# A change to a kernel

A Trainium2 kernel in raw Bass. Each change is traced through the code before it is run; then its result is given, and at the end why.

## The inputs

From the reference program:

~~~python
kernel_name = 'mk_xattn_seq_d4_seqx_r8_04a61a'
~~~

The reference program's inputs, by name, type and shape:

~~~text
x: float32 [16, 128, 256]
ctx_2048: float32 [16, 128, 256]
mask_Bx1x2048_bf1: bool [16, 1, 256]
mask_1x1xSxS2_fc1: float32 [1, 1, 128, 128]
mask_Bx1xSxS2_ff1: float32 [16, 1, 128, 128]
L0_xattn_ln1_scale: float32 [256]
L0_xattn_ln1_offset: float32 [256]
L0_xattn_wq1: float32 [256, 2048]
L0_xattn_bq1: float32 [2048]
L0_xattn_wk1: float32 [256, 2048]
L0_xattn_bk1: float32 [2048]
L0_xattn_wv1: float32 [256, 2048]
L0_xattn_bv1: float32 [2048]
L0_xattn_wo1: float32 [2048, 256]
L0_xattn_bo1: float32 [256]
L0_xattn_bias_k1: float32 [1, 1, 16, 128]
L0_xattn_bias_v1: float32 [1, 1, 16, 128]
L0_xattn_ln2_scale: float32 [256]
L0_xattn_ln2_offset: float32 [256]
L0_xattn_wq2: float32 [256, 2048]
L0_xattn_bq2: float32 [2048]
L0_xattn_wk2: float32 [256, 2048]
L0_xattn_bk2: float32 [2048]
L0_xattn_wv2: float32 [256, 2048]
L0_xattn_bv2: float32 [2048]
L0_xattn_wo2: float32 [2048, 256]
L0_xattn_bo2: float32 [256]
L0_xattn_bias_k2: float32 [1, 1, 16, 128]
L0_xattn_bias_v2: float32 [1, 1, 16, 128]
L0_xattn_ln_mlp_scale: float32 [256]
L0_xattn_ln_mlp_offset: float32 [256]
L0_xattn_w_fc1: float32 [256, 1024]
L0_xattn_b_fc1: float32 [1024]
L0_xattn_w_fc2: float32 [1024, 256]
L0_xattn_b_fc2: float32 [256]
L1_xattn_Wq: float32 [128, 128]
L1_xattn_bq: float32 [128]
L1_xattn_Wk: float32 [128, 128]
L1_xattn_bk: float32 [128]
L1_xattn_Wv: float32 [128, 128]
L1_xattn_bv: float32 [128]
L2_xattn_ln1_s: float32 [256]
L2_xattn_ln1_b: float32 [256]
L2_xattn_w_qkv: float32 [256, 768]
L2_xattn_b_qkv: float32 [768]
L2_xattn_w_ao: float32 [256, 256]
L2_xattn_b_ao: float32 [256]
L2_xattn_ln2_s: float32 [256]
L2_xattn_ln2_b: float32 [256]
L2_xattn_w_q: float32 [256, 256]
L2_xattn_b_q: float32 [256]
L2_xattn_w_kv: float32 [256, 512]
L2_xattn_b_kv: float32 [512]
L2_xattn_w_co: float32 [256, 256]
L2_xattn_b_co: float32 [256]
L2_xattn_ln3_s: float32 [256]
L2_xattn_ln3_b: float32 [256]
L2_xattn_w1: float32 [256, 1024]
L2_xattn_b1: float32 [1024]
L2_xattn_w2: float32 [1024, 256]
L2_xattn_b2: float32 [256]
L3_xattn_Wq: float32 [128, 128]
L3_xattn_Wk: float32 [128, 128]
L3_xattn_Wv: float32 [128, 128]
L3_xattn_Wo: float32 [128, 128]
L3_xattn_ln_q_g: float32 [128]
L3_xattn_ln_q_b: float32 [128]
L3_xattn_ln_kv_g: float32 [128]
L3_xattn_ln_kv_b: float32 [128]
L3_xattn_ffn_ln_g: float32 [128]
L3_xattn_ffn_ln_b: float32 [128]
L3_xattn_W1: float32 [128, 256]
L3_xattn_b1: float32 [256]
L3_xattn_W2: float32 [256, 128]
L3_xattn_b2: float32 [128]
~~~

## The kernel

This version passes the check below. Parts that the changes do not touch are left out, as marked.

~~~python
from contextlib import ExitStack
import numpy as np
import concourse.bass as bass
from concourse import mybir
from concourse.alu_op_type import AluOpType as ALU
F32 = mybir.dt.float32
F32R = mybir.dt.float32r
I32 = mybir.dt.int32
U8 = mybir.dt.uint8
ACT = mybir.ActivationFunctionType
X_AXIS = mybir.AxisListType.X
P = 128
B = 16
D = 256
# ... lines 15 to 19 left out
GROUP = 4
GROUPS = B // GROUP
# ... lines 22 to 27 left out
SLOTS = 2
ROUNDS = B // SLOTS
HN = 16
# ... lines 31 to 33 left out
PACK = 4
PACKS = HN // PACK
STEPS = HN // PACK
QUAD = P // PACK
UNITS = D // P
SHIFT = 3 * QUAD
HALF_HEADS = HN // 2
ds = bass.ds
class Statistics:
    def __init__(self, sums, mean_var, rstd, shifted, work):
        self.sums, self.mean_var, self.rstd, self.shifted, self.work = sums, mean_var, rstd, shifted, work
class FeedForward:
    def __init__(self, sem):
        self.chain = sem("ff_chain")
# ... lines 48 to 50 left out
        self.up_ready = sem("ff_up_ready")
        self.hidden_ready = sem("ff_hidden_ready")
        self.down_ready = sem("ff_down_ready")
        self.x_added = sem("ff_x_added")
class FeedForward3:
    def __init__(self, sem):
        self.chain = sem("ff3_chain")
# ... lines 58 to 62 left out
        self.up_ready = sem("ff3_up_ready")
        self.hidden_ready = sem("ff3_hidden_ready")
        self.down_ready = sem("ff3_down_ready")
class Masked:
    def __init__(self, sem, name):
# ... lines 68 to 94 left out
        self.x_added = sem(f"{name}_x_added")
class Packed:
    def __init__(self, sem, name):
# ... lines 98 to 102 left out
        self.q_projected = sem(f"{name}_q_projected")
# ... lines 104 to 118 left out
        self.shifted = sem(f"{name}_shifted")
# ... lines 120 to 123 left out
        self.heads_taken = sem(f"{name}_heads_taken")
        self.result = sem(f"{name}_result")
        self.x_added = sem(f"{name}_x_added")
class Schedule:
    def __init__(self, turned, q, q_side, k, v):
# ... lines 129 to 134 stand in the diff
MAXIMA_TURNED = (11, 3)
class Chain:
    def __init__(self, engine, sem, base=0):
        self.engine, self.sem, self.base, self.steps = engine, sem, base, 0
    def mark(self, instruction):
        self.steps += 1
        instruction.then_inc(self.sem, 1)
    def join(self):
        self.engine.wait_ge(self.sem, self.base + self.steps)
    def link(self, instruction):
        self.mark(instruction)
        self.join()
NEWTON = 3 * 3
def inverse_root(dve, chain, out, var, shifted, work, guess=True, newton=range(NEWTON)):
# ... lines 149 to 161 left out
    for k, row in enumerate(rows):
# ... lines 163 to 181 left out
    last = PAIRS * GROUPS
# ... lines 183 to 206 left out
def program(nc, t, out, outer):
    def sem(name):
        return outer.enter_context(nc.semaphore(name))
    def sbuf(scope, name, shape, dtype=F32):
        return scope.enter_context(nc.sbuf_tensor(name, shape, dtype))
    bank = [outer.enter_context(nc.psum_tensor(f"bank{k}", [P, BANK], F32)) for k in range(8)]
# ... lines 213 to 216 left out
    stats = Statistics(
        sums=sbuf(outer, "stat_sums", [P, 4, 6]), mean_var=sbuf(outer, "mean_var", [P, 4, 2]),
        rstd=sbuf(outer, "rstd", [P, 4]), shifted=sbuf(outer, "stat_shifted", [P, 4]),
        work=sbuf(outer, "stat_work", [P, 4]))
# ... lines 221 to 229 left out
    hidden = sbuf(outer, "hidden", [P, F0 // P, SLOTS * P])
# ... lines 231 to 256 left out
    with ExitStack() as scope1:
        head_of_8 = sbuf(scope1, "head_of_8", [P, HN])
        head_of_16 = sbuf(scope1, "head_of_16", [P, HN // 2])
        vn = [sbuf(scope1, f"vn{u}", [P, UNITS, HN, QUAD]) for u in range(SLOTS)]
        cn = [sbuf(scope1, f"cn{u}", [P, D]) for u in range(SLOTS)]
        maxima = [sbuf(scope1, f"maxima{u}", [P, HN, UNITS]) for u in range(SLOTS)]
        max_high = [sbuf(scope1, f"max_high{k}", [HALF_HEADS * UNITS, P], F32R) for k in range(2)]
        max_low = [sbuf(scope1, f"max_low{k}", [HALF_HEADS * UNITS, P], F32R) for k in range(2)]
# ... lines 265 to 270 stand in the diff
        heads_t = [sbuf(scope1, f"heads_t{u}", [P, D]) for u in range(SLOTS)]
        part_of_head = sbuf(scope1, "part_of_head", [P, PACK])
        wq_packed = sbuf(scope1, "wq_packed", [P, PACKS, PACK, QUAD])
        wk_packed = sbuf(scope1, "wk_packed", [P, PACKS, PACK, QUAD])
        q_packed = [sbuf(scope1, f"q_packed{u}", [P, PACKS, D], F32R) for u in range(SLOTS)]
        k_packed = [sbuf(scope1, f"k_packed{u}", [P, PACKS, D], F32R) for u in range(SLOTS)]
        keys_in = [sbuf(scope1, f"keys_in{u}", [P, D]) for u in range(SLOTS)]
        sums_copy = sbuf(scope1, "sums_copy", [P, PACKS, D])
        wv1 = sbuf(scope1, "wv1", [P, P])
        bias1 = sbuf(scope1, "bias1", [P, 2, PACKS])
        bq1 = sbuf(scope1, "bq1", [P, PACKS])
        bv1 = sbuf(scope1, "bv1", [P, 1, P])
        mask_keys = sbuf(scope1, "mask_keys", [P, B, 2])
        valid = sbuf(scope1, "valid", [P, B])
        key_mean = sbuf(scope1, "key_mean", [P, 1])
# ... lines 286 to 291 stand in the diff
        self_mask = sbuf(scope1, "self_mask", [P, 2, P])
        positions = sbuf(scope1, "positions", [P, D])
        w3 = sbuf(scope1, "w3", [P, 4, P])
        ln3 = sbuf(scope1, "ln3", [P, 6])
        w3_up = sbuf(scope1, "w3_up", [P, D])
# ... lines 297 to 299 left out
        with ExitStack() as scope_raw:
            w_rows1 = sbuf(scope_raw, "w_rows1", [P, 3, P])
            mask_own_bytes = sbuf(scope_raw, "mask_own_bytes", [B, D], U8)
            mask_own = sbuf(scope_raw, "mask_own", [B, D])
            mask_bytes = sbuf(scope_raw, "mask_bytes", [P, B, D], U8)
# ... lines 305 to 308 left out
        with ExitStack() as scope_spread:
            q_spread = [sbuf(scope_spread, f"q_spread{u}", [P, HN, D], F32R) for u in range(SLOTS)]
            with ExitStack() as scope_early:
                mask_rows = sbuf(scope_early, "mask_rows", [P, B, D])
                mean_t = sbuf(scope_early, "mean_t", [P, B, D])
                std_t = sbuf(scope_early, "std_t", [P, B, D])
# ... lines 315 to 363 left out
    x_added = sem("x_added")
    later_loaded = sem("later_loaded")
    weights2_loaded = sem("weights2_loaded")
    attention2_loaded = sem("attention2_loaded")
    masks_ready = sem("masks_ready")
# ... lines 369 to 374 stand in the diff
    ff = FeedForward(sem)
    ff3 = FeedForward3(sem)
    pk = Packed(sem, "pk")
    n2 = Masked(sem, "n2")
    pk.placed = sem("pk_placed")
# ... lines 380 to 403 left out
    for k, name in enumerate(norms):
        part = ("_scale", "_offset") if name.startswith("L0") else ("_s", "_b")
# ... lines 406 to 411 left out
    def rows(name):
        return t[name].rearrange("(c p) n -> p c n", p=P)
    def row(name):
# ... lines 415 to 437 left out
    later_count = 16 * len(later_loads)
# ... lines 439 to 448 left out
    def _(pe):
# ... lines 450 to 480 left out
        def pairs(layer):
# ... lines 482 to 484 left out
            def project(gg, k, pair, piece):
                kind, half = piece // 2, piece % 2
# ... lines 487 to 563 left out
        def feed_forward(which, weights_loaded):
# ... lines 565 to 590 left out
            first = ROUNDS * which
# ... lines 592 to 597 left out
        def packed_window(third, prepare, finish, values, at):
            s = pk
            def window(b, u, core, carry, following, ahead, further, next_turn, ahead_turn):
# ... lines 601 to 629 left out
                for j in range(HN):
                    if core:
# ... lines 632 to 637 left out
                        last.then_inc(s.shifted, 1)
                    if following:
                        if j % HALF_HEADS == 0:
                            pe.wait_ge(s.k_low, 2 * (n + 1) + j // HALF_HEADS + 1)
                        if j % SPREAD == 0:
                            pe.wait_ge(s.spread, HN // SPREAD * (n + 1) + j // SPREAD + 1)
# ... lines 644 to 649 left out
                    if j % PACK == 1 and (j > 1 and core or j == 1 and carry):
# ... lines 651 to 654 left out
                        pe.wait_ge(s.exp_ready, HN * n + j - 1)
# ... lines 656 to 667 left out
                    if core and j == MAXIMA_TURNED[1]:
                        if carry:
                            pe.wait_ge(s.sums_copied, PACKS * n)
# ... lines 671 to 677 left out
                    if following and j == MAXIMA_TURNED[0]:
                        if core:
                            pe.wait_ge(s.sums_copied, PACKS * n + 2)
                        turn_maxima(n + 1, 0, maxima[1 - u])
                    if ahead and j == at.q[0]:
                        if third and carry:
                            pe.wait_ge(s.x_added, n)
# ... lines 685 to 691 left out
                    if ahead and j == at.q[1]:
                        if third:
                            pe.wait_ge(s.k_low, 2 * (n + 2) + 1)
                        elif carry:
                            pe.wait_ge(s.x_added, n)
# ... lines 697 to 710 left out
                    if ahead and j == at.k[0]:
# ... lines 712 to 714 left out
                        elif not third:
                            pe.wait_ge(s.q_low, 2 * (n + 2) + 1)
                        project("k", 0, 0)
                    if ahead and j == at.k[1]:
                        pe.wait_ge(s.q_low, 2 * (n + 2) + (1 if third else 2))
                        project("k", 1, 1)
            over_steps(pe, window)
        def layer1():
            s = pk
            pe.wait_ge(later_loaded, later_count)
            pe.wait_ge(masks_ready, 1)
            for k in range(3):
                pe.transpose(bank[0][:, k * P:(k + 1) * P], w_rows1[:, k, :], ident[:, :])
            for c in range(2):
# ... lines 729 to 734 stand in the diff
                if j == 9:
                    pe.wait_ge(s.heads_taken, UNITS * n)
                    for m in range(2):
                        for unit in range(UNITS):
                            last = pe.transpose(side[1][:, (2 * m + unit) * P:(2 * m + unit + 1) * P],
# ... lines 740 to 742 left out
        def layer2(cross):
            s = n2
            pe.wait_ge(attention2_loaded, loads2_count)
            def window(b, u, core, carry, following, ahead, further, next_turn, ahead_turn):
# ... lines 747 to 892 left out
    def _(act):
# ... lines 894 to 898 left out
        def split_normed(layer, g):
# ... lines 900 to 904 left out
            for c in range(DC):
                act.wait_ge(normed_turned, DC * r + c + 1)
                after(act, normed_low_ready, DC * (r - 1) + c + 1)
                act.activation(normed[:, c, :], bank[4 + 2 * (g % 2) + c][:, :], ACT.Identity, bias=norm_offset[:, layer, c:c + 1],
                               scale=norm_scale[:, layer, c:c + 1]).then_inc(normed_ready, 1)
# ... lines 910 to 954 left out
        def feed_forward(which, norm, function):
            s = ff
            def scale(r):
                act.wait_ge(s.turned, r + 1)
                for c in range(DC):
                    act.activation(hidden_in[:, c, :], bank[0][:, c * D:(c + 1) * D], ACT.Identity, bias=norm_offset[:, norm, c:c + 1],
                                   scale=norm_scale[:, norm, c:c + 1]).then_inc(s.in_ready, 1)
            def gelus(r, more):
                for f in range(F0 // P):
                    act.wait_ge(s.up_ready, F0 // P // 2 * r + f // 2 + 1)
# ... lines 965 to 968 left out
            first = ROUNDS * which
# ... lines 970 to 973 left out
        def packed_window(third, prepare, finish, q_bias, k_bias, at):
            s = pk
            def high(name, m, half, slot):
# ... lines 977 to 979 left out
                act.wait_ge(projected, 2 * m + half + 1)
# ... lines 981 to 989 left out
            def window(b, u, core, carry, following, ahead, further, next_turn, ahead_turn):
                n = b + B * third
                for j in range(HN):
                    if following and j == 0:
                        high("k", n + 1, 1, 1 - u)
                    if j % PACK == 2 and (j > 2 and core or j == 2 and carry):
                        g = (j - 6) // PACK if j > 2 else PACKS - 1
                        act.wait_ge(s.sums, PACKS * n + j // PACK)
# ... lines 998 to 1002 left out
                    if core:
                        act.wait_ge(s.shifted, HN * n + j + 1)
# ... lines 1005 to 1011 left out
                    if ahead and j == at.q[1] + 1:
                        high("q", n + 2, 1, u)
                    if ahead and j == at.k[0] + 1:
                        high("k", n + 2, 0, u)
            over_steps(act, window)
        def layer1():
# ... lines 1018 to 1021 left out
            def finish(b, n, j):
                if j == 10:
                    act.wait_ge(s.result, n)
                    act.sem_inc(idle, 1)
                    act.activation(mean_t[:, ds(b - 1, 1), :].rearrange("p a d -> p (a d)"), side[1][:, 0:D], ACT.Copy)
# ... lines 1027 to 1034 stand in the diff
            def window(b, u, core, carry, following, ahead, further, next_turn, ahead_turn):
                n = b + B * cross
                for j in range(STEPS):
                    g = STEPS * n + j
                    turns = j >= 2 and core or j < 2 and carry
                    if following and j == 1:
                        act.wait_ge(s.projected, n + 2)
                        for c in range(DC):
                            act.activation(qn[1 - u][:, c * P:(c + 1) * P], aux[1][:, c * P:(c + 1) * P], ACT.Identity,
                                           bias=b_q2[:, cross, c:c + 1], scale=SCALE2)
# ... lines 1045 to 1055 left out
                    if j >= 1 and core or j == 0 and carry:
                        act.wait_ge(s.max_ready, g)
                        k = (j - 1) % 2
                        for h in range(PACK):
                            part = slice(h * P, (h + 1) * P)
# ... lines 1061 to 1074 left out
        def layer3():
            s = pk
            def prepare(b, u, j):
                if j == 10:
# ... lines 1079 to 1082 left out
                    act.activation(keys_in[u][:, :], side[0][:, D:2 * D], ACT.Identity,
                                   bias=ln3[:, 3:4], scale=ln3[:, 2:3]).then_inc(s.in_ready, 1)
# ... lines 1085 to 1089 left out
        def feed_forward3():
            s = ff3
            def copy(i):
                after(act, s.turned, i)
                act.sem_inc(idle, 1)
                act.activation(rows3[:, :, :], x[:, ds(SLOTS * i, SLOTS), :], ACT.Copy).then_inc(s.x_copied, 1)
            def hidden_layer(i, more):
# ... lines 1097 to 1099 left out
                act.activation(hidden3_in[:, :], bank[1][:, :], ACT.Identity, bias=ln3[:, 5:6], scale=ln3[:, 4:5]).then_inc(s.in_ready, 1)
                for f in range(2):
                    act.wait_ge(s.up_ready, 2 * i + f + 1)
                    act.activation(hidden3[:, f, :], bank[2 + f][:, :], ACT.Gelu, bias=b3_up[:, f:f + 1]).then_inc(s.hidden_ready, 1)
            act.wait_ge(pk.x_added, 2 * B)
# ... lines 1105 to 1119 left out
    def _(dve):
        def spread_over(tile, shape, axis):
            return tile.unsqueeze(axis).broadcast_to(shape)
        def split_context(g):
            tok = slice(g * TOK, (g + 1) * TOK)
            for c in range(DC):
                dve.wait_ge(ctx_high_ready, DC * g + c + 1)
                dve.tensor_tensor(ctx_low[:, c, tok], bank[2 * (g % 2) + c][:, :], ctx_high[:, c, tok].bitcast(F32),
                                  ALU.subtract).then_inc(ctx_low_ready, 1)
# ... lines 1129 to 1179 left out
        def pairs(layer):
# ... lines 1181 to 1190 left out
            def window(g, k, pair, core, carry, following):
                gg = g + PAIRS * GROUPS * layer
                for b in range(GROUP):
# ... lines 1194 to 1217 left out
                    if b == 3 and core or b == 1 and carry:
                        done = 2 * gg + b // 2
                        n, half = (k if b == 3 else k - 1) % GROUPS, 1 - b // 2
                        rows = x[:, GROUP * n + 2 * half:GROUP * n + 2 * half + 2, :]
                        dve.wait_ge(out_ready, done)
                        dve.wait_ge(x_added, done - 8 + ADD_CREDIT)
                        dve.tensor_tensor(rows, rows, out_bank[:, :].rearrange("p (b d) -> p b d", b=2), ALU.add).then_inc(x_added, 1)
# ... lines 1225 to 1229 left out
            dve.wait_ge(x_added, 8 * PAIRS * (layer + 1) + ADD_CREDIT)
        def feed_forward(which, bias):
            s = ff
            steps = NORM_TWO + 1
            first = ROUNDS * which
# ... lines 1235 to 1243 left out
            def add(i):
                dve.wait_ge(s.down_ready, first + i + 1)
                both = x[:, ds(SLOTS * i, SLOTS), :]
                dve.tensor_tensor(both, both, bank[5][:, :].rearrange("p (u d) -> p u d", u=SLOTS), ALU.add)\
                   .then_inc(s.x_added, 1)
# ... lines 1249 to 1253 left out
            dve.wait_ge(s.x_added, first + ROUNDS)
# ... lines 1255 to 1262 left out
        def packed_window(third, prepare, finish, values, q_bias, k_bias, at):
            s = pk
            def low(name, m, half, slot):
                high, target, bias, quad, ready = ((s.q_high, q_packed[slot], q_bias, 2, s.q_low) if name == "q" else
                                                   (s.k_high, k_packed[slot], k_bias, 1, s.k_low))
                dve.wait_ge(high, 2 * m + half + 1)
                rows = slice(quad * QUAD, (quad + 1) * QUAD)
# ... lines 1270 to 1279 left out
            def split_maxima(m, half, early):
                k = 2 * m + half + 1
                turned = spare[0:HALF_HEADS * UNITS, half * P:(half + 1) * P]
                if early:
                    dve.wait_ge(s.max_turned, k)
                    dve.tensor_copy(max_high[half][:, :], turned).then_inc(s.max_high, 1)
                else:
                    dve.wait_ge(s.max_high, k)
                    dve.tensor_tensor(max_low[half][:, :], turned, max_high[half][:, :].bitcast(F32), ALU.subtract).then_inc(s.max_low, 1)
            def window(b, u, core, carry, following, ahead, further, next_turn, ahead_turn):
                n = b + B * third
                for j in range(HN):
# ... lines 1292 to 1301 left out
                    if following:
                        dve.wait_ge(s.scores, HN * (n + 1) + j + 1)
                        dve.tensor_reduce(maxima[1 - u][:, j, :],
                                          head_scores[packed_scores(1 - u, j)][:, :].rearrange("p (a k) -> p a k", a=UNITS),
                                          X_AXIS, ALU.max, negate=True).then_inc(s.max_ready, 1)
# ... lines 1307 to 1312 left out
                    if carry:
                        finish(b, n, j, False)
                    if ahead:
                        prepare(b + 2, n + 2, u, j, ahead_turn, following, False)
                    if ahead and j == at.q[0] + 2:
# ... lines 1318 to 1323 stand in the diff
                        low("k", n + 2, 0, u)
            over_steps(dve, window)
        def layer1():
# ... lines 1327 to 1355 stand in the diff
                    return
                chain = Chain(dve, s.prep_chain[0], KEYS * n)
                mask = mask_rows[:, ds(b, 1), :].rearrange("p a d -> p (a d)")
                source = cn[u][:, :]
                if j == 2:
# ... lines 1361 to 1363 left out
                    chain.mark(dve.tensor_tensor(scratch1[:, :], source, mask, ALU.mult))
                elif j == 3:
                    chain.steps = 1
                    chain.join()
                    chain.mark(dve.tensor_reduce(key_mean[:, :], scratch1[:, :], X_AXIS, ALU.add))
                elif j == 4:
# ... lines 1370 to 1376 left out
                else:
                    chain.steps = 4
                    chain.join()
                    dve.tensor_scalar(keys_in[u][:, :], scratch1[:, :], key_mean[:, 0:1], None, ALU.add).then_inc(s.in_ready, 1)
            def values_of(b, n, u, step):
                chain = Chain(dve, s.values_chain, VALUES * n)
                v = scratch_values[:, :].rearrange("p (c d) -> p c d", c=2)
                if step == 1:
# ... lines 1385 to 1387 left out
                    dve.tensor_tensor(v, side[0][:, 0:D].rearrange("p (c d) -> p c d", c=2),
                                      bv1[:, :, :].broadcast_to([P, 2, P]), ALU.add).then_inc(s.v_taken, 1)
                if step in (2, 3):
# ... lines 1391 to 1396 left out
                    ins = dve.tensor_scalar(vn[u][:, c, :, 16], ones[:, :], valid_key, None, ALU.mult)
                    if c:
                        ins.then_inc(s.v_ready, 1)
# ... lines 1400 to 1402 left out
            def moments(b, n, j, early):
# ... lines 1404 to 1406 left out
                chain = Chain(dve, s.heads_chain[0], HEADS * (n - 1))
                sums = side[unit][:, :].rearrange("p (h e) -> p h e", h=HN)
                mean, square = heads_out[unit][:, 0:P], heads_out[unit][:, P:2 * P]
                chain.steps = 4 * unit + (0, 1, 2, 4)[2 * (j % 2) + (not early)]
                if j % 2 == 0 and early:
                    dve.wait_ge(s.sums_turned, UNITS * (n - 1) + unit + 1)
                    chain.mark(dve.reciprocal(inverse[:, unit, :].unsqueeze(2), sums[:, :, 16:17]))
                elif j % 2 == 0:
                    chain.join()
                    chain.mark(weighted(unit, mean, sums[:, :, 0:8]))
                elif early:
                    chain.join()
                    chain.mark(weighted(unit, square, sums[:, :, 8:16]))
                    chain.mark(dve.tensor_tensor(scratch_heads[unit], mean, mean, ALU.mult))
                else:
# ... lines 1422 to 1449 stand in the diff
                chain = setup
                for u in range(SLOTS):
                    chain.mark(dve.memset(vn[u][:, 0, :, 16], 1.0))
                chain.join()
            NORM = 1 + 1 + 11 + 1
            def norm_row(n, b, u, j):
                chain = Chain(dve, s.norm_chain, NORM * n)
                row = x[:, ds(b, 1), :].rearrange("p a d -> p (a d)")
                if j == 0:
                    chain.mark(dve.bn_stats(stats.sums[:, 0, :], row))
                    chain.join()
                    dve.sem_inc(idle, 1)
                    chain.mark(dve.bn_aggr(stats.mean_var[:, 0, :], stats.sums[:, 0, :]))
                    chain.join()
                elif j == 1:
# ... lines 1465 to 1472 left out
            def window(b, u, core, carry, following, ahead, further, next_turn, ahead_turn):
                n = b + B * cross
                mask = cross_mask[u] if cross else self_mask
                for j in range(STEPS):
                    g = STEPS * n + j
                    if j >= 1 and core or j == 0 and carry:
                        k = (j - 1) % 2
                        dve.wait_ge(s.mask_added, g)
                        dve.tensor_reduce(neg_max[k][:, 0:PACK], scores_masked[k][:, :].rearrange("p (h k) -> p h k", h=PACK),
                                          X_AXIS, ALU.max, negate=True).then_inc(s.max_ready, 1)
                    if core:
# ... lines 1484 to 1486 left out
                        dve.tensor_tensor(scores_masked[j % 2][:, :].rearrange("p (h k) -> p h k", h=PACK),
                                          score_bank[j % 2][:, :].rearrange("p (h k) -> p h k", h=PACK),
                                          mask[:, 0:1, :].broadcast_to(wide), ALU.mult).then_inc(s.masked, 1)
                    if ahead:
                        norm_row(n + 2, b + 2, u, j)
                    if following and j == 2:
                        dve.wait_ge(s.values, n + 2)
                        after(dve, s.sums, STEPS * n)
                        dve.tensor_tensor(vn[1 - u][:, 0, :, 0:16], aux[0][:, 0:D].rearrange("p (h e) -> p h e", h=HN),
                                          b_v2[:, cross, :].rearrange("p (h e) -> p h e", h=HN), ALU.add).then_inc(s.v_ready, 1)
# ... lines 1497 to 1506 left out
                    if carry and j == 3:
                        dve.wait_ge(s.result, n)
                        row = x[:, ds(b - 1, 1), :].rearrange("p a d -> p (a d)")
                        dve.tensor_tensor(row, row, aux[2][:, D:2 * D], ALU.add).then_inc(s.x_added, 1)
            over_steps(dve, window)
            dve.wait_ge(s.x_added, B * (1 + cross))
        def norm_columns(chain, tiles, outs, sem_ready):
            row_statistics(dve, chain, tiles, stats, idle)
            for k, (tile, target) in enumerate(zip(tiles, outs)):
                ins = dve.tensor_scalar(target, tile, stats.mean_var[:, k, 0:1], stats.rstd[:, k:k + 1], ALU.subtract, ALU.mult)
                if k < len(tiles) - 1:
                    chain.mark(ins)
            ins.then_inc(sem_ready, 1)
            chain.join()
        def layer3():
# ... lines 1522 to 1534 left out
            def inputs_of(b, n, u, j, turn, following, early):
# ... lines 1536 to 1549 left out
                elif j in (7, 8) and not early:
# ... lines 1551 to 1553 left out
                    for k in (2 * (j - 7), 2 * (j - 7) + 1):
                        ins = dve.tensor_scalar(targets[k], tiles[k], stats.mean_var[:, k, 0:1], stats.rstd[:, k:k + 1],
# ... lines 1556 to 1558 left out
                        else:
                            ins.then_inc(s.rows_normed, 1)
            def values_of(b, n, u, step):
# ... lines 1562 to 1564 left out
                dve.tensor_copy(vn[u][:, :, :, 0:8], side[1][:, 0:D].rearrange("p (c h e) -> p c h e", c=2, h=HN)).then_inc(s.v_ready, 1)
            def heads_of(b, n, j, early):
# ... lines 1567 to 1574 left out
                elif j == 10 and not early:
                    dve.wait_ge(s.result, n)
                    row = x[:, ds(b - 1, 1), :].rearrange("p a d -> p (a d)")
                    dve.tensor_tensor(row, row, side[1][:, 0:D], ALU.add).then_inc(s.x_added, 1)
            packed_window(1, inputs_of, heads_of, values_of, None, None, SCHEDULE3)
            dve.wait_ge(s.x_added, 2 * B)
        def feed_forward3():
# ... lines 1582 to 1592 left out
            def add(i):
                dve.wait_ge(s.down_ready, i + 1)
                dve.wait_ge(out_stored, 16 * (i + 1))
                dve.scalar_tensor_tensor(result[:, :, :], bank[4][:, :].rearrange("p (u d) -> p u d", u=SLOTS), b3_down[:, 0:1],
                                         x[:, ds(SLOTS * i, SLOTS), :], ALU.add, ALU.add).then_inc(result_ready, 1)
# ... lines 1598 to 1603 left out
        dve.sem_inc(x_added, ADD_CREDIT)
# ... lines 1605 to 1616 left out
    def _(pool):
# ... lines 1618 to 1620 left out
        chain = Chain(pool, ident_ready)
        chain.link(pool.memset(zero[:, :], 0.0))
        chain.link(pool.memset(ident[:, :], 0.0))
        chain.link(pool.affine_select(out=ident[:, :], in_=ident[:, :], compare_op=ALU.not_equal, fill=1.0, base=0,
                                      pattern=[[-1, P]], channel_multiplier=1))
        pool.sem_inc(weights_split, 1)
        steps = 9
        for layer in range(2):
            with pool.Fori(0, PAIRS // 2) as i:
                for slot in range(2):
# ... lines 1631 to 1634 left out
                    pool.wait_ge(x_added, 8 * (p - 1) + ADD_CREDIT)
                    chain.mark(copy(columns[slot][:, :, :], pair_columns[:, :, :]))
                    for kind in range(4):
                        chain.link(copy(wh[:, kind, :], pair_weights[:, kind, :]))
                        chain.mark(pool.tensor_tensor(wl[:, kind, :], pair_weights[:, kind, :], wh[:, kind, :].bitcast(F32),
                                                      ALU.subtract))
                    chain.join()
                    pool.tensor_tensor(value_bias[slot][:, 0, :], pair_rows[:, 0, :], pair_rows[:, 1, :], ALU.subtract)\
                        .then_inc(weights_split, 1)
        pool.wait_ge(x_added, 8 * 2 * PAIRS + ADD_CREDIT)
        for size, target in ((8, head_of_8), (16, head_of_16)):
            n = P // size
            chain = Chain(pool, head_steps, 3 * (size // 16))
            chain.link(pool.memset(target[:, :], 1.0))
            chain.link(pool.affine_select(out=target[:, :], in_=target[:, :], compare_op=ALU.is_ge, fill=0.0, base=0,
# ... lines 1650 to 1655 stand in the diff
                pool.wait_ge(s.loaded[slot], 16 * (ROUNDS + turn + 1))
                pool.sem_inc(idle, 1)
                pool.tensor_tensor(placed_packed[:, 0, :], x[:, ds(m, 1), :].rearrange("p a d -> p (a d)"),
                                   positions[:, :], ALU.add).then_inc(s.placed, 1)
                pool.tensor_tensor(placed_packed[:, 1, :], cn[slot][:, :], positions[:, :], ALU.add).then_inc(s.placed, 1)
            if third:
                place(0, 0, 0)
            def inverse_roots(m):
                chain = Chain(pool, s.rstd_ready, RSTD_STEPS * m)
                rstd, shifted, work = stats.rstd[:, :], stats.shifted[:, :], stats.work[:, :]
                def step(instruction):
                    chain.link(instruction)
# ... lines 1668 to 1677 left out
            def window(b, u, core, carry, following, ahead, further, next_turn, ahead_turn):
                n = b + B * third
                def spread(m, slot, pack):
                    pool.wait_ge(s.q_low, 2 * m + pack // 2 + 1)
                    for first in range(PACK * pack, PACK * (pack + 1), SPREAD):
                        heads = slice(first - PACK * pack, first - PACK * pack + SPREAD)
                        wide = [P, SPREAD, D]
                        pool.tensor_tensor(q_spread[slot][:, first:first + SPREAD, :],
                                           q_packed[slot][:, pack:pack + 1, :].bitcast(F32).broadcast_to(wide),
                                           part_of_head[:, heads].unsqueeze(2).broadcast_to(wide), ALU.mult).then_inc(s.spread, 1)
                def spread_ahead(packs):
                    for pack in packs:
                        if core:
                            pool.wait_ge(s.shifted, HN * n + PACK * (pack + 1))
                        spread(n + 2, u, pack)
                if third:
                    if following:
                        if carry:
                            pool.wait_ge(s.shifted, HN * n)
                        spread(n + 1, 1 - u, 2)
                    if ahead:
                        inverse_roots(b + 2)
                    if following:
                        spread(n + 1, 1 - u, 3)
                    if further:
                        pool.wait_ge(s.turned, b + 3)
# ... lines 1704 to 1711 stand in the diff
            def window(b, u, core, carry, following, ahead, further, next_turn, ahead_turn):
                n = b + B * cross
                mask = cross_mask[u] if cross else self_mask
                wide = [P, PACK, P]
                def spread(m):
                    c, first = m // 2, PACK * m % 8
                    pool.tensor_tensor(km[1 - u][:, m * BANK:(m + 1) * BANK].rearrange("p (h k) -> p h k", h=PACK),
                                       kn[1 - u][:, c * P:(c + 1) * P].unsqueeze(1).broadcast_to(wide),
                                       head_of_16[:, first:first + PACK].unsqueeze(2).broadcast_to(wide), ALU.mult)\
                        .then_inc(s.spread, 1)
                for j in range(STEPS):
                    if core:
                        pool.wait_ge(s.masked, STEPS * n + j + 1)
                        scores = scores_masked[j % 2][:, :].rearrange("p (h k) -> p h k", h=PACK)
                        pool.tensor_tensor(scores, scores, mask[:, 1:2, :].broadcast_to(wide), ALU.add).then_inc(s.mask_added, 1)
                    if following and j == 1:
                        pool.wait_ge(s.qk_ready, n + 2)
                        spread(0)
                    elif following and j == 2:
                        spread(1)
                        spread(2)
# ... lines 1733 to 1738 stand in the diff
        pool.wait_ge(ff.x_added, 2 * ROUNDS)
        spread_queries(1)
    @block.sync
    def _(sp):
        def load_pair(layer, p, q):
            k = str(layer + 1)
            sp.wait_ge(weights_split, p + 1)
            cols = ds(q * D, D)
            for m, name in enumerate("qkv"):
                sp.dma_start(pair_weights[:, m, :].rearrange("p (c n) -> p c n", c=DC),
                             rows(f"L0_xattn_w{name}{k}")[:, :, cols]).then_inc(pair_loaded, 16)
            sp.dma_start(pair_weights[:, 3, :].rearrange("p (h n) -> p h n", h=2),
                         rows(f"L0_xattn_wo{k}")[:, ds(q * 2, 2), :]).then_inc(pair_loaded, 16)
            for m, name in enumerate(("bq", "bk")):
# ... lines 1753 to 1763 left out
        def load_x(g):
            part = slice(GROUP * g, GROUP * (g + 1))
            sp.dma_start(x[:, part, :], t["x"][part].rearrange("b p d -> p b d")).then_inc(x_loaded[g], 16)
# ... lines 1767 to 1781 left out
        for layer in range(2):
            with sp.Fori(0, PAIRS) as q:
                load_pair(layer, PAIRS * layer + q, q)
            if layer == 0:
                sp.dma_start(w_up[:, :, :], rows("L0_xattn_w_fc1")).then_inc(weights0_loaded, 16)
                sp.dma_start(w_down[:, :, :], rows("L0_xattn_w_fc2")).then_inc(weights0_loaded, 16)
        sp.wait_ge(x_added, 8 * 2 * PAIRS + ADD_CREDIT)
        sp.wait_ge(weights_split, 2 * PAIRS + 1)
        for target, source in later_loads:
            sp.dma_start(target, source, allow_slow_non_contiguous=True).then_inc(later_loaded, 16)
        def load_rows(sem, u, b):
            sp.dma_start(cn[u][:, :], ctx[ds(b, 1)].rearrange("a p d -> p (a d)")).then_inc(sem, 16)
        def attend(third, free):
            s = pk
            def move_maxima(n, half, slot):
                sp.wait_ge(s.max_low, 2 * n + half + 1)
# ... lines 1798 to 1833 left out
        sp.dma_start(w_up[:, :, :], rows("L2_xattn_w1")).then_inc(weights2_loaded, 16)
        sp.dma_start(w_down[:, :, :], rows("L2_xattn_w2")).then_inc(weights2_loaded, 16)
# ... lines 1836 to 1870 left out
~~~

## The check

Each version is built for the chip and then run in the instruction-level simulator with its race detector on. The run must end, and the outputs must be finite and agree with the reference within bounds. A version can fail by a data race, a semaphore race, a deadlock, NaN or inf, wrong values, a read of memory that it has not written, or a refusal by the build. The simulator fills memory that was never written with NaN and refuses most reads of bytes that still belong to an earlier tile.

## Change 1, to the kernel above

~~~diff
--- before.py
+++ after.py
@@ -129,6 +129,7 @@
         self.turned, self.q, self.q_side, self.k, self.v = turned, q, q_side, k, v
 SCHEDULE1 = Schedule(turned=(3, 3), q=(6, 11), q_side=(0, 1), k=(12, 15), v=9)
 SCHEDULE3 = Schedule(turned=(3, 5), q=(12, 14), q_side=(1, 0), k=(11, 15), v=7)
+STD_PARTS = 4
 PREP3 = 4 + 4 + 3
 RSTD_STEPS = 2 + 3 * 4
 SPREAD = 2
@@ -265,6 +266,7 @@
         neg_max = [sbuf(scope1, f"neg_max{k}", [P, 4]) for k in range(2)]
         probs = [sbuf(scope1, f"probs{k}", [P, BANK]) for k in range(2)]
         probs_t = [sbuf(scope1, f"probs_t{k}", [P, BANK]) for k in range(8)]
+        all_ones = probs[0][:, 0:P]
         ones = sbuf(scope1, "ones", [P, HN])
         inverse = sbuf(scope1, "inverse", [P, 2, HN])
         heads_out = [sbuf(scope1, f"heads_out{k}", [P, D]) for k in range(2)]
@@ -286,6 +288,8 @@
         scratch1 = sbuf(scope1, "scratch1", [P, D])
         scratch_values = sbuf(scope1, "scratch_values", [P, D])
         row_sums = sbuf(scope1, "row_sums", [P, 6, B])
+        x_stats = sbuf(scope1, "x_stats", [P, B, 6])
+        x_moments = sbuf(scope1, "x_moments", [P, B, 2])
         b_qk2 = sbuf(scope1, "b_qk2", [P, 2, 2, DC])
         b_q2 = sbuf(scope1, "b_q2", [P, 2, DC])
         b_v2 = sbuf(scope1, "b_v2", [P, 2, D])
@@ -369,6 +373,9 @@
     masks_turned = sem("masks_turned")
     head_steps = sem("head_steps")
     setup_chain = sem("setup_chain")
+    x_masked = sem("x_masked")
+    moments_masked = sem("moments_masked")
+    x_measured = sem("x_measured")
     std_ready = sem("std_ready")
     out_stored = sem("out_stored")
     result_ready = sem("result_ready")
@@ -729,6 +736,9 @@
                 last = pe.transpose(bank[1][:, c * B:(c + 1) * B], mask_own[:, c * P:(c + 1) * P], ident[0:B, 0:B])
             last.then_inc(masks_turned, 1)
             pe.wait_ge(packed_ready, 1)
+            for c in range(2):
+                last = pe.matmul(bank[1][:, 0:B], all_ones, mask_keys[:, :, c], start=c == 0, stop=c == 1)
+            last.then_inc(masks_turned, 1)
             def prepare(b, n, j, core, following, ahead):
                 pass
             def finish(n, j, core, following):
@@ -1027,8 +1037,10 @@
                     act.activation(std_t[:, ds(b - 1, 1), :].rearrange("p a d -> p (a d)"), side[1][:, D:2 * D], ACT.Relu)\
                        .then_inc(s.x_added, 1)
             packed_window(0, prepare, finish, bq1, bias1[:, 1, :], SCHEDULE1)
-            act.wait_ge(s.x_added, B)
-            act.activation(std_t[:, :, :], std_t[:, :, :], ACT.Sqrt).then_inc(std_ready, 1)
+            for part in range(STD_PARTS):
+                first, end = (B * k // STD_PARTS for k in (part, part + 1))
+                act.wait_ge(moments_masked, end)
+                act.activation(std_t[:, first:end, :], std_t[:, first:end, :], ACT.Sqrt).then_inc(std_ready, 1)
         def layer2(cross):
             s = n2
             norm = 3 + cross
@@ -1318,6 +1330,10 @@
                         low("q", n + 2, 0, u)
                     if ahead and j == at.q[1] + 2:
                         low("q", n + 2, 1, u)
+                    if following and not third and j == HN - 1:
+                        dve.wait_ge(x_masked, b + 2)
+                        dve.bn_stats(x_stats[:, ds(b + 1, 1), :].rearrange("p a k -> p (a k)"),
+                                     x[:, ds(b + 1, 1), :].rearrange("p a d -> p (a d)")).then_inc(x_measured, 1)
                     if following and j == at.q[1] + 2 - HN:
                         low("q", n + 1, 1, 1 - u)
                     if ahead and j == at.k[0] + 2:
@@ -1327,29 +1343,22 @@
             s = pk
             dve.wait_ge(later_loaded, later_count)
             chain = setup
-            chain.mark(dve.tensor_copy(mask_own[:, :], mask_own_bytes[:, :]))
-            chain.mark(dve.memset(ones[:, :], 1.0))
-            for u in range(SLOTS):
-                chain.mark(dve.memset(vn[u][:, :, :, :], 0.0))
-                chain.mark(dve.memset(q_packed[u][SHIFT:P, :, :].bitcast(F32), 0.0))
-                chain.mark(dve.memset(k_packed[u][SHIFT:P, :, :].bitcast(F32), 1.0))
             chain.mark(dve.tensor_scalar(bq1[:, :], bias1[:, 0, :], SCALE1, None, ALU.mult))
             chain.mark(dve.tensor_scalar(b_q2[:, :, :], b_qk2[:, :, 0, :], SCALE2, None, ALU.mult))
             chain.mark(dve.tensor_scalar(self_mask[:, 1, :], self_mask[:, 0, :], NEG_BIG, -NEG_BIG, ALU.mult, ALU.add))
-            chain.join()
-            dve.tensor_copy(mask_rows[:, :, :], mask_bytes[:, :, :]).then_inc(masks_ready, 1)
+            dve.wait_ge(head_steps, 6)
+            chain.mark(dve.tensor_reduce(part_of_head[:, :], head_of_8[:, 0:3 * PACK].rearrange("p (a h) -> p h a", a=3),
+                                         X_AXIS, ALU.add))
             dve.wait_ge(masks_ready, 1)
-            chain.link(dve.tensor_reduce(valid[:, :], mask_rows[:, :, :], X_AXIS, ALU.add))
-            chain.link(dve.reciprocal(valid[:, :], valid[:, :]))
             dve.wait_ge(masks_turned, 1)
             pack_weights(chain, bank[0][:, 0:P], bank[0][:, P:2 * P])
             chain.mark(dve.tensor_copy(wv1[:, :], bank[0][:, 2 * P:3 * P]))
             chain.mark(dve.tensor_copy(mask_keys[:, :, :].rearrange("p b c -> p c b"),
                                        bank[1][:, 0:2 * B].rearrange("p (c b) -> p c b", c=2)))
-            dve.wait_ge(head_steps, 6)
-            chain.link(dve.tensor_reduce(part_of_head[:, :], head_of_8[:, 0:3 * PACK].rearrange("p (a h) -> p h a", a=3),
-                                         X_AXIS, ALU.add))
+            chain.join()
             dve.sem_inc(packed_ready, 1)
+            dve.wait_ge(masks_turned, 2)
+            chain.link(dve.reciprocal(valid[:, :], bank[1][:, 0:B]))
             KEYS, VALUES, HEADS = 4, 5, 8
             def keys_of(b, n, u, j, turn, following, early):
                 if early or j not in (2, 3, 4, 9, 10):
@@ -1422,28 +1431,32 @@
                     chain.join()
                     dve.tensor_tensor(square, square, scratch_heads[unit], ALU.subtract).then_inc(s.heads_taken, 1)
             packed_window(0, keys_of, moments, values_of, bq1, bias1[:, 1, :], SCHEDULE1)
-            dve.wait_ge(s.x_added, B)
             chain = setup
-            n, mean, var, rstd, shifted, work = (row_sums[:, k, :] for k in range(6))
-            chain.link(dve.tensor_tensor(x[:, :, :], x[:, :, :], mask_rows[:, :, :], ALU.mult))
-            for half in range(2):
-                part = slice(half * B // 2, (half + 1) * B // 2)
-                chain.link(dve.tensor_tensor(hidden[:, :, :], x[:, part, :], x[:, part, :], ALU.mult))
-                chain.link(dve.tensor_reduce(var[:, part], hidden[:, :, :], X_AXIS, ALU.add))
-            chain.link(dve.tensor_reduce(mean, x[:, :, :], X_AXIS, ALU.add))
-            chain.link(dve.tensor_tensor(mean, mean, valid[:, :], ALU.mult))
-            chain.mark(dve.tensor_tensor(n, mean, mean, ALU.mult))
-            chain.link(dve.tensor_tensor(var, var, valid[:, :], ALU.mult))
-            chain.link(dve.tensor_tensor(var, var, n, ALU.subtract))
+            scale, mean, var, rstd, shifted, work = (row_sums[:, k, :] for k in range(6))
+            dve.wait_ge(x_measured, B)
+            for b in range(B):
+                chain.mark(dve.bn_aggr(x_moments[:, b, :], x_stats[:, b, :]))
+            chain.join()
+            chain.mark(dve.tensor_scalar(scale, valid[:, :], float(D), None, ALU.mult))
+            chain.link(dve.tensor_tensor(var, x_moments[:, :, 0], x_moments[:, :, 0], ALU.mult))
+            chain.link(dve.tensor_tensor(var, var, x_moments[:, :, 1], ALU.add))
+            chain.mark(dve.tensor_tensor(mean, x_moments[:, :, 0], scale, ALU.mult))
+            chain.link(dve.tensor_tensor(var, var, scale, ALU.mult))
+            chain.link(dve.tensor_tensor(work, mean, mean, ALU.mult))
+            chain.link(dve.tensor_tensor(var, var, work, ALU.subtract))
             chain.link(dve.tensor_scalar(var, var, 0.0, None, ALU.max))
             inverse_root(dve, chain, rstd, var, shifted, work)
-            for b in range(B):
-                chain.mark(dve.tensor_scalar(x[:, b, :], x[:, b, :], mean[:, b:b + 1], rstd[:, b:b + 1], ALU.subtract, ALU.mult))
+            for part in range(STD_PARTS):
+                dve.wait_ge(std_ready, part + 1)
+                rows = range(part * B // STD_PARTS, (part + 1) * B // STD_PARTS)
+                for b in rows:
+                    chain.mark(dve.scalar_tensor_tensor(x[:, b, :], x[:, b, :], mean[:, b:b + 1], std_t[:, b, :],
+                                                        ALU.subtract, ALU.mult))
+                chain.join()
+                for b in rows:
+                    chain.mark(dve.scalar_tensor_tensor(x[:, b, :], x[:, b, :], rstd[:, b:b + 1], mean_t[:, b, :],
+                                                        ALU.mult, ALU.add))
             chain.join()
-            dve.wait_ge(std_ready, 1)
-            chain.link(dve.tensor_tensor(x[:, :, :], x[:, :, :], std_t[:, :, :], ALU.mult))
-            chain.link(dve.tensor_tensor(x[:, :, :], x[:, :, :], mean_t[:, :, :], ALU.add))
-            chain.link(dve.tensor_tensor(x[:, :, :], x[:, :, :], mask_rows[:, :, :], ALU.mult))
         def layer2(cross):
             s = n2
             if not cross:
@@ -1650,6 +1663,19 @@
                                           pattern=[[-size, n]], channel_multiplier=1))
             chain.link(pool.affine_select(out=target[:, :], in_=target[:, :], compare_op=ALU.is_ge, fill=0.0, base=size - 1,
                                           pattern=[[size, n]], channel_multiplier=-1))
+        def constants1():
+            pool.wait_ge(later_loaded, later_count)
+            pool.wait_ge(ff.up_ready, 1)
+            chain = Chain(pool, head_steps, 6)
+            chain.link(pool.memset(ones[:, :], 1.0))
+            chain.link(pool.memset(all_ones, 1.0))
+            for u in range(SLOTS):
+                chain.link(pool.memset(vn[u][:, :, :, :], 0.0))
+                chain.link(pool.memset(q_packed[u][SHIFT:P, :, :].bitcast(F32), 0.0))
+                chain.link(pool.memset(k_packed[u][SHIFT:P, :, :].bitcast(F32), 1.0))
+            chain.link(pool.tensor_copy(mask_own[:, :], mask_own_bytes[:, :]))
+            pool.tensor_copy(mask_rows[:, :, :], mask_bytes[:, :, :]).then_inc(masks_ready, 1)
+            pool.wait_ge(masks_ready, 1)
         def spread_queries(third):
             s = pk
             def place(m, slot, turn):
@@ -1704,8 +1730,20 @@
                         place(b + 3, 1 - u, ahead_turn + u)
                     if ahead:
                         spread_ahead((0, 1))
-                elif ahead:
-                    spread_ahead(range(PACKS))
+                else:
+                    if following:
+                        pool.wait_ge(s.q_projected, 2 * (n + 2))
+                        row = x[:, ds(b + 1, 1), :].rearrange("p a d -> p (a d)")
+                        pool.tensor_tensor(row, row, mask_rows[:, ds(b + 1, 1), :].rearrange("p a d -> p (a d)"), ALU.mult)\
+                            .then_inc(x_masked, 1)
+                    if ahead:
+                        spread_ahead(range(PACKS))
+                    if carry:
+                        pool.wait_ge(s.x_added, n)
+                        for k, moment in enumerate((mean_t, std_t)):
+                            row = moment[:, ds(b - 1, 1), :].rearrange("p a d -> p (a d)")
+                            ins = pool.tensor_tensor(row, row, mask_rows[:, ds(b - 1, 1), :].rearrange("p a d -> p (a d)"), ALU.mult)
+                        ins.then_inc(moments_masked, 1)
             over_steps(pool, window)
         def layer2(cross):
             s = n2
@@ -1733,6 +1771,7 @@
                     elif following and j == 3:
                         spread(3)
             over_steps(pool, window)
+        constants1()
         spread_queries(0)
         layer2(0)
         layer2(1)
~~~

### Trace

1. The hunks in order.
- A constant `STD_PARTS = 4`.
- `all_ones = probs[0][:, 0:P]`, an alias of the first 512 bytes per partition of `probs[0]`.
- `x_stats` [P,16,6] and `x_moments` [P,16,2], 384 + 128 bytes per partition.
- Semaphores `x_masked`, `moments_masked`, `x_measured`.
- PE layer1: two accumulating matmuls into `bank[1][:, 0:16]`, then a second `masks_turned`.
- ACT layer1: one Sqrt becomes four, gated by `moments_masked`.
- DVE packed window: `bn_stats` of one x row at j = 15.
- DVE layer1 setup: memsets and mask copies leave, `part_of_head` moves up, `valid` comes from `bank[1]`.
- DVE layer1 tail: statistics from `x_moments`, final scaling in four parts.
- Pool: new `constants1`, and masking of x, `mean_t` and `std_t` in the third == 0 window.
- The call `constants1()` before `spread_queries(0)`.

2. Who writes the removed constants now, and before which read?
- Pool links memsets of `ones`, `all_ones`, both `vn`, both `q_packed[96:128]` and both `k_packed[96:128]`, then links the copy of `mask_own`.
- It then copies `mask_rows` with `masks_ready` += 1. Each link joins, so `masks_ready` = 1 means all of these have landed.
- DVE executes `dve.wait_ge(masks_ready, 1)` before any use of `vn`, `ones` or `mask_rows`. PE waits `masks_ready` before transposing `mask_own`.
- `all_ones` reaches PE the same way. ACT writes `q_packed` only after PE's projections, which stand behind both waits.
- Pool's operands are all SBUF, and a memset or cast copy is an operation the engine has.

3. Does sharing `head_steps` confuse a wait?
- Size 8 uses base 0 and three links; size 16 uses base 3*(16//16) = 3 and three more. `constants1` starts at base 6, with links to 7, 8, then six for the slots, then `mask_own`: final value 15.
- DVE waits for 6, and both `head_of_*` are finished at 6. All increments come from one engine, each joined before the next. `part_of_head` reads `head_of_8` after that wait.

4. Can `constants1` hang or start too early?
- It waits `later_loaded`, whose DMAs SP issues after `x_added` and `weights_split` reach `2 * PAIRS + 1`. Pool raised `weights_split` that far before reaching this code.
- `ff.up_ready` comes from PE in the first feed-forward, and nothing printed makes that need Pool's later work.
- Early overwriting of older scopes: `x_added` at its final attention value and a started feed-forward precede every write.

5. Aliased space: `scope_raw` closes before `scope_spread` opens, so `q_spread` may overlay `w_rows1`, `mask_own` and `mask_bytes`.
- Pool reads `mask_bytes` for `mask_rows` and then waits `masks_ready` itself, so that read is complete.
- PE's reads of `w_rows1` and `mask_own` precede its projections in program order. Pool's `spread` waits `q_low`, which follows those projections. The overlay stays ordered.

6. The count matmul. The stationary operand is [128,128] of ones and the moving operand is `mask_keys[:, :, c]`, [128,16] at step 2; the output is [128,16] fp32 in one bank.
- start at c = 0 and stop at c = 1 give one group, which sums 256 mask entries per item into every partition.
- `mask_keys` is joined before `packed_ready`, and the same join finishes DVE's reads of `bank[0]` and `bank[1]`. PE writes `bank[1]` only afterwards.
- DVE waits `masks_turned` 2 and takes the reciprocal. One PSUM input is legal.

7. Could PE go on and write `bank[1]` while that reciprocal reads it? The PSUM page of the Trainium skill makes any same-bank, same-quadrant overlap a collision.
- Scores need `k_low`, a DVE increment after the reciprocal. Keys need `in_ready`, also DVE and also later.
- The q projection in the first ahead window (j = 6) waits `x_added` only under carry and writes a `side` bank. The lines giving `side` its bank number, and any further wait there, are left out. This stays open only if `side` contains bank 1.

8. The x masking counts. Pool in window b waits `q_projected` ≥ 2(b+2), the second half of item b+1; ACT's `2 * m + half + 1` confirms two per item.
- First trip b = -1: wait 2, row 0, `x_masked` → 1. DVE at j = 15 waits b+2 = 1.
- Middle b = 6: wait 16, row 7, `x_masked` → 8, DVE waits 8. Last b = 14: wait 32, row 15, count 16, and `x_measured` reaches 16.
- The only visible reader of the unmasked row is the q projection, already complete. Pool's `place` is under third.

9. Deadlock over these waits.
- q for item b+1 was projected in window b-1, where Pool already waited `q_low` for it, so the first wait is met at once.
- The carry wait in window w is `x_added` ≥ w, raised by ACT at its j = 10. It stands after `spread_ahead`, so the spreads PE needs are already issued. While ahead and core hold, `spread_ahead` has also waited for all 16 `shifted` of the window.
- DVE at j = 15 of w+1 needs Pool past window w, and so ACT at j = 10 of w, which needs nothing from DVE in w+1. No cycle appears.

10. Moments. Pool multiplies `mean_t`, then `std_t`, and increments on the second only.
- The GPSIMD page says cores do not wait for one another, but each core takes instructions in order and completion needs all eight. Completion of `std_t` therefore covers each core's earlier share of `mean_t`.
- The pair does not read each other's output. ACT waits 4, 8, 12, 16, then takes Sqrt of those rows, and DVE waits `std_ready` 1 to 4.
- The removed DVE `x_added` wait is covered through that chain.

11. Arithmetic. With m and v over 256 masked values, m² + v is the mean square; times 256/count it becomes the sum over count.
- `mean` = m*256/count, and `var` subtracts its square. `scale` is joined by the next link before use, and `mean` by the `var*scale` link before `work`.
- The result is (x-mean)*std*mask*rstd + mean_t*mask. Off the mask it is 0, as before. Sqrt of a masked relu is finite.
- Each part joins between its two in-place passes.

12. `bn_stats` and `bn_aggr` get 256 elements with 6 outputs, and 6 inputs with 2 outputs, the shapes `norm_row` uses. `norm_row` has `sem_inc(idle, 1)` before `bn_aggr`, and the new code omits it. No printed line states the reason, so a refusal cannot be derived.
- Space grows by 512 bytes and the total cannot be formed.

13. Every visible count, order and formula closes. The riskiest new access is DVE's read of `bank[1]` for `valid` after `packed_ready`. `masks_turned` 2 orders it after its producer, and the later key and score writes are held by DVE's own increments. The q projection's bank is the residue, followed by the missing `idle` step. The forecast is a pass, with a race next in likelihood.

Verdict before the run: it passes the check (chance of passing: 73 in 100).

### Result

The version passed the check.

## Why change 1 passed

A near version failed with a data race:

~~~text
RaceCondition: Serialization hazard (Pool instruction with Q7 core 6 writing SBUF partitions 96-111 then Pool instruction with Q7 core 0 writing SBUF partitions 96-111): the earlier instruction is Pool instruction #181 and engine Pool is only synchronized with Pool instructions through #178 when the current instruction issues; two Q7 cores both reading, or both writing, the same 16 SBUF partitions at the same time can corrupt data and hang the Pool engine (seen on trn2 hardware). Make the Pool engine wait for the earlier instruction's completion before it issues the current one.
Earlier instruction:
[cut]
~~~

From that version to this one:

~~~diff
--- before.py
+++ after.py
@@ -1667,11 +1667,12 @@
             pool.wait_ge(later_loaded, later_count)
             pool.wait_ge(ff.up_ready, 1)
-            pool.memset(ones[:, :], 1.0)
-            pool.memset(all_ones, 1.0)
+            chain = Chain(pool, head_steps, 6)
+            chain.link(pool.memset(ones[:, :], 1.0))
+            chain.link(pool.memset(all_ones, 1.0))
             for u in range(SLOTS):
-                pool.memset(vn[u][:, :, :, :], 0.0)
-                pool.memset(q_packed[u][SHIFT:P, :, :].bitcast(F32), 0.0)
-                pool.memset(k_packed[u][SHIFT:P, :, :].bitcast(F32), 1.0)
-            pool.tensor_copy(mask_own[:, :], mask_own_bytes[:, :])
+                chain.link(pool.memset(vn[u][:, :, :, :], 0.0))
+                chain.link(pool.memset(q_packed[u][SHIFT:P, :, :].bitcast(F32), 0.0))
+                chain.link(pool.memset(k_packed[u][SHIFT:P, :, :].bitcast(F32), 1.0))
+            chain.link(pool.tensor_copy(mask_own[:, :], mask_own_bytes[:, :]))
             pool.tensor_copy(mask_rows[:, :, :], mask_bytes[:, :, :]).then_inc(masks_ready, 1)
             pool.wait_ge(masks_ready, 1)
~~~

The place where the near version broke is `constants1`, where Pool takes over memsets that DVE used to issue and so mixes start partitions. `vn[u][:, :, :, :]` starts at partition 0, so Q7 core 6 writes partitions 96-111. `q_packed[u][SHIFT:P, :, :]` starts at `SHIFT` = 3 * 32 = 96, so core 0 writes the same 96-111.

The Trainium skill's GPSIMD page says consecutive Pool instructions are no barrier between the cores. The message adds the deciding rule: two cores both writing the same 16 partitions must be separated by a completion wait. It names partitions, not buffers.

The near version issued these memsets bare. Its message names core 6, then core 0, on 96-111, with Pool synchronized only through #178 while the earlier instruction is #181. The pair is likely the `vn` memset and the `q_packed` memset after it. The return from `k_packed[u][SHIFT:P, :, :]` to the next slot's `vn` would cross the same way; that was not run.

Here every memset goes through `chain.link`, whose `join` executes `wait_ge` on `head_steps` before Pool issues the next one. In the earlier kernel the memsets of `vn`, `q_packed` and `k_packed` stood on `dve`, which has no Q7 cores, so `chain.mark` without a join did not meet this hazard.

On a chip. No chip run of this version is shown, and a pass in the simulator leaves that open.

The trace in hindsight. No conclusion is false here, but two details are loose. Step 4, as worded, gives `x_added` the count of `weights_split`: SP waits for `x_added` at `8 * 2 * PAIRS + ADD_CREDIT`, and only `weights_split` at `2 * PAIRS + 1`. The `x_added` wait that step 7 places at j = 6 is printed under `third and carry`, which is narrower than carry alone. Step 2 decided it by noting that "Each link joins", and step 3's count holds: 6 + 2 + 6 + 1 = 15. Neither asked why the links must be there: memsets starting at 0 and at 96 put cores 6 and 0 on partitions 96-111. Step 13 ranked the bank 1 read and the missing `idle` step as the risks instead. The pass settles both doubts for the checker only. Steps 5 and 7 rested on left-out lines, the overlay and the bank of `side`; step 12 left the reason for `idle` open.

To carry over. When memsets move from the Vector engine to Pool, compare the start partitions of consecutive Pool instructions, even on different buffers. Where different Q7 cores would write the same 16 partitions, check that a completion wait stands between them.
